# A change to a kernel

A Trainium2 kernel in raw Bass. Each change is traced through the code before it is run; then its result is given, and at the end why.

## The inputs

From the reference program:

~~~python
kernel_name = 'mk_hybrid_d1_jaxref_r8_0af0e0'
~~~

The reference program's inputs, by name, type and shape:

~~~text
L0_attn_a_x: float32 [2, 2048, 128]
L0_attn_a_w_a: float32 [128, 128]
L0_attn_a_w_x: float32 [128, 128]
L0_attn_a_w_out: float32 [128, 64]
L0_attn_a_mat_v_real: float32 [64, 64]
L0_attn_a_mat_v_imag: float32 [64, 64]
L0_attn_a_last_hidden_real: float32 [64]
L0_attn_a_last_hidden_imag: float32 [64]
L0_attn_b_W_qkv: float32 [384, 128]
L0_attn_b_W_out: float32 [128, 128]
L0_ffn_norm_weight: float32 [128]
L0_ffn_router_weight: float32 [16, 128]
L0_ffn_router_bias: float32 [16]
L0_ffn_fc1_weight: float32 [16, 512, 128]
L0_ffn_fc1_bias: float32 [16, 512]
L0_ffn_fc2_weight: float32 [16, 128, 512]
L0_ffn_fc2_bias: float32 [16, 128]
~~~

## The kernel

This version passes the check below. Parts that the changes do not touch are left out, as marked.

~~~python
from contextlib import ExitStack
import concourse.bass as bass
from concourse import mybir
F32 = mybir.dt.float32
BF16 = mybir.dt.bfloat16
F16 = mybir.dt.float16
I32 = mybir.dt.int32
U32 = mybir.dt.uint32
ALU = mybir.AluOpType
ACT = mybir.ActivationFunctionType
AX = mybir.AxisListType
P = 128
EPS = 1e-5
class Count:
    def __init__(self, engine, sem):
        self.engine, self.sem, self.n = engine, sem, 0
    def did(self, instruction):
        instruction.then_inc(self.sem, 1)
        self.n += 1
    def settle(self):
        self.engine.wait_ge(self.sem, self.n)
    def step(self, instruction):
        self.did(instruction)
        self.settle()
def build(nc, x, wa, wx, wo, vr, vi, vrT, viT, h0r, h0i, wqkvT, woutT, nw, rwT, rb, f1T, f1b, f2T, f2b, out):
    NB, LT, D = x.shape
    INNER = vr.shape[0]
    NTOK = NB * LT
    NT = NTOK // P
    TPG = 4
    NG = NT // TPG
    GW = TPG * P
    NK = LT // GW
    LEVELS = LT.bit_length() - 1
    NE = rwT.shape[1]
    NF = f1T.shape[2]
    FT = NF // P
    CAP = NTOK // NE
    TW = D + NE
# ... lines 40 to 46 stand in the diff
            return ctx.enter_context(nc.sbuf_tensor(name, shape, dt))
        def sem(name):
            return ctx.enter_context(nc.semaphore(name))
        ps = ctx.enter_context(nc.psum_tensor("ps", [P, 8, GW], F32))
        xs = sb("xs", [P, NT, D])
        xT = sb("xT", [P, NTOK])
        tb = sb("tb", [P, NT, TW])
        tbf = tb[:, :, :].rearrange("p a b -> p (a b)")
        ident = sb("ident", [P, P])
        ones = sb("ones", [P, P])
        bst = sb("bst", [P, NT, 6])
        sd = sb("sd", [P, 8, NT])
# ... lines 59 to 65 stand in the diff
        XX = sb("XX", [P, 2, P])
# ... lines 67 to 73 stand in the diff
        def carve(n):
            off[0] += n
            return arena[:, off[0] - n:off[0]]
        av = carve(2 * LT).rearrange("p (c t) -> p c t", c=2)
        lev = carve(2 * LT).rearrange("p (c t) -> p c t", c=2)
        SS = carve(2 * LT).rearrange("p (c t) -> p c t", c=2)
        XC = carve(2 * (LT + 1)).rearrange("p (c t) -> p c t", c=2)
        sq = carve(4 * GW).rearrange("p (c t) -> p c t", c=4)
        assert off[0] <= 18440
# ... lines 83 to 88 stand in the diff
        f2w = sb("f2w", [P, NE, FT, D])
        b1 = sb("b1", [P, NE, FT])
        nwc = sb("nwc", [P, 1])
        rwp = sb("rwp", [P, 2, 32])
        rbc = sb("rbc", [P, 1])
        same = sb("same", [P, P], F16)
        before = sb("before", [P, P], F16)
# ... lines 96 to 103 stand in the diff
        tku = tk[:, :].bitcast(U32)
        cn = sb("cn", [P, 4], F16)
        idx = sb("idx", [P, 2 * NE], U32)
        zero = tbf[:, 3000:3000 + TPG * AW]
        off[0] = 0
        L = carve(GW)
        cnt = carve(GW)
        csg = carve(GW)
        exs = carve(GW)
        lesum = carve(2 * NE)
        rinv = carve(NT)
# ... lines 115 to 120 stand in the diff
        xeT = carve(2 * CAP).rearrange("p (r s) -> p r s", r=2)
        hT = carve(2 * FT * CAP).rearrange("p (r f s) -> p r f s", r=2, f=FT)
        yv = carve(2 * 2 * AW).rearrange("p (r h w) -> p r h w", r=2, h=2)
        b2 = carve(NE * D).rearrange("p (e d) -> p e d", e=NE)
        assert off[0] <= 18440
        HD = 8
# ... lines 127 to 132 left out
        off[0] = 0
# ... lines 134 to 141 left out
        wb_in = sem("wb_in")
        vpad_zero = sem("vpad_zero")
        b8_ready = sem("b8_ready")
        q_prod, q_min, q_exp, q_ready, q4_ready = (sem(n) for n in ("q_prod", "q_min", "q_exp", "q_ready", "q4_ready"))
        k_prod, k_min, k_exp, k_ready = (sem(n) for n in ("k_prod", "k_min", "k_exp", "k_ready"))
        v_prod, v_ready, kt_prod, kt_ready = (sem(n) for n in ("v_prod", "v_ready", "kt_prod", "kt_ready"))
        qz_ready, den_prod, den_ready = (sem(n) for n in ("qz_ready", "den_prod", "den_ready"))
        sc_prod, sc_masked, num_prod, num_used, s_upd = (sem(n) for n in ("sc_prod", "sc_masked", "num_prod", "num_used", "s_upd"))
        fin_prod, x3_ready = sem("fin_prod"), sem("x3_ready")
        wf_in = [sem(f"wf_in{q}") for q in range(4)]
# ... lines 152 to 158 stand in the diff
        cand_ready, cnt_ready, seg16, seg_diff, onehot, slots_ready, idx_ready = (
            sem(n) for n in ("cand_ready", "cnt_ready", "seg16", "seg_diff", "onehot", "slots_ready", "idx_ready"))
# ... lines 161 to 166 stand in the diff
        w_in = sem("w_in")
        stored = sem("stored")
        consts = sem("consts")
        dstep, pstep, gstep = sem("dstep"), sem("pstep"), sem("gstep")
        vp_ready, root_ready = sem("vp_ready"), sem("root_ready")
        normed, transposed, xT_ready = sem("normed"), sem("transposed"), sem("xT_ready")
        nw_sq, nw_norm, nw_Y, nw_Z, nw_X, nw_new = (sem(s) for s in ("nw_sq", "nw_norm", "nw_Y", "nw_Z", "nw_X", "nw_new"))
# ... lines 174 to 182 stand in the diff
        def _(sp):
            for t, src in ((RT[0:64, 0:64], vrT), (RT[64:128, 64:128], vrT), (RT[0:64, 64:128], viT), (RT[64:128, 0:64], viT),
                           (Rm[0:64, 0:64], vr), (Rm[64:128, 64:128], vr), (Rm[0:64, 64:128], vi), (Rm[64:128, 0:64], vi)):
                sp.dma_start(t, src).then_inc(inv_in, 16)
            for g in [b * NK + k for k in range(NK) for b in range(NB)]:
                b, k = divmod(g, NK)
                sp.dma_start(xs[:, g * TPG:(g + 1) * TPG, :],
                             x[b, k * GW:(k + 1) * GW, :].rearrange("(t p) d -> p t d", p=P)).then_inc(x_in[g], 16)
            sp.dma_start(waT[:, 0:2, :], wa).then_inc(wab_in, 16)
            sp.dma_start(waT[:, 2:4, :], wx).then_inc(wab_in, 16)
# ... lines 193 to 201 stand in the diff
                sp.dma_start(rbc[c * NE:(c + 1) * NE, :], rb).then_inc(fb_in, 16)
            sp.dma_start(wqkv[:, :, :], wqkvT.rearrange("d (i n) -> d i n", i=3)).then_inc(wb_in, 16)
            sp.dma_start(wou[:, :], woutT).then_inc(wb_in, 16)
            sp.wait_ge(consts, 2)
            for i in range(2):
                sp.dma_start(rwp[:, i, i * NE:(i + 1) * NE], rwT).then_inc(router_in, 16)
            for q in range(4):
                e = slice(4 * q, 4 * q + 4)
                sp.dma_start(f1w[:, e, :], f1T[:, e, :]).then_inc(wf_in[q], 16)
# ... lines 211 to 218 stand in the diff
                sp.wait_ge(tab_ready, f + 1)
                for q in range(4):
                    t = slice(8 * q, 8 * q + 8)
                    sp.dma_start(tab[f][q * 1024:(q + 1) * 1024, :].rearrange("(t p) w -> p t w", p=P), tb[:, t, :]
                                 ).then_inc(tab_stored, 16)
                sp.wait_ge(cnt_ready, f + 1)
                sp.dma_start(cntd[f][:, :], cnt).then_inc(cnt_stored, 16)
                sp.wait_ge(cnt_stored, 16 * (f + 1))
# ... lines 227 to 236 stand in the diff
                b, k = divmod(g, NK)
                sp.wait_ge(x_ready, NG + g + 1)
                sp.dma_start(out[b, k * GW:(k + 1) * GW, :].rearrange("(t p) d -> p t d", p=P),
                             xs[:, g * TPG:(g + 1) * TPG, :]).then_inc(stored, 16)
            sp.wait_ge(stored, 16 * NG)
        @block.gpsimd
        def _(pool):
            G = Count(pool, gstep)
            G.did(pool.memset(ident[:, :], 0.0))
            G.did(pool.memset(ones[:, :], 1.0))
            G.settle()
            for t, fill in ((ident[:, :], 1.0),):
# ... lines 249 to 254 stand in the diff
            G.did(pool.memset(ione[:, 0:31], 1))
            G.did(pool.memset(ione[:, 31:32], 0))
            G.did(pool.memset(ish[:, 31:32], 0))
# ... lines 258 to 271 left out
            G.step(pool.affine_select(out=b8, in_=ones[:, :].rearrange("p (j e) -> p j e", e=HD), compare_op=ALU.is_ge, fill=0.0,
                                      base=0, pattern=[[-HD, P // HD], [0, HD]], channel_multiplier=1))
# ... lines 274 to 277 left out
            lo = 0
            A = av
            for lv in range(1, LEVELS):
# ... lines 281 to 288 left out
                pool.tensor_tensor(B[:, 0, :], t1[:, 0, :], t2[:, 1, :], ALU.subtract).then_inc(lev_ready, 1)
                pool.tensor_tensor(B[:, 1, :], t1[:, 1, :], t2[:, 0, :], ALU.add).then_inc(lev_ready, 1)
                pool.wait_ge(lev_ready, 2 * lv)
# ... lines 292 to 298 stand in the diff
                    if e >= RX:
                        pool.wait_ge(y_ready, f * NE + e - RX + 1)
                    for h in range(2):
# ... lines 302 to 305 left out
                for e in range(RX - 1):
                    gather(e)
                for e in range(NE):
# ... lines 309 to 321 stand in the diff
            feed(1)
        @block.scalar
        def _(act):
            act.wait_ge(inv_in, 16 * 8)
            nc.scalar.activation(Zm[:, :], Rm[:, :], ACT.Square, accum_out=nrm[:, 0:1]).then_inc(nw_sq, 1)
            def root(run):
                act.wait_ge(vp_ready, run + 1)
                nc.scalar.activation(s_rt, s_vp, ACT.Sqrt).then_inc(root_ready, 1)
            def keep_xT(run, n, g):
                act.wait_ge(transposed, run * NG + n + 1)
                nc.scalar.activation(xT[:, g * GW:(g + 1) * GW], ps[:, 6 + n % 2, :], ACT.Copy).then_inc(xT_ready, 1)
            root(0)
            def squares(k):
                act.wait_ge(projected, k + 1)
                if k >= 1:
                    act.wait_ge(mag_ready, k)
# ... lines 338 to 343 stand in the diff
                nc.scalar.activation(rt2, mag, ACT.Sqrt).then_inc(rooted, 1)
            for k in range(NK):
                for b in range(NB):
                    keep_xT(0, 2 * k + b, b * NK + k)
                if k >= 1:
                    squares(k - 1)
            squares(NK - 1)
            def feed(f):
                run = 1 + 2 * f
                root(run)
                act.wait_ge(fb_in, 16 * (2 + NCH))
                for n in range(NG):
                    act.wait_ge(transposed, run * NG + n + 1)
                    nc.scalar.activation(xT[:, n * GW:(n + 1) * GW], ps[:, 6 + n % 2, :], ACT.Copy, scale=nwc[:, 0:1]
                                         ).then_inc(xT_ready, 1)
                act.wait_ge(exp_in, f + 1)
                nc.scalar.activation(exs, exs, ACT.Exp).then_inc(exped, 1)
                for e in range(NE):
# ... lines 362 to 365 left out
                    for t in range(FT):
                        last = nc.scalar.activation(hT[:, e % 2, t, :],
# ... lines 368 to 374 left out
            for n in range(NG):
# ... lines 376 to 388 left out
                for i in range(4):
                    last = nc.scalar.activation(dst[:, :, i, HD * i:HD * i + HD], src[:, :, i, :], ACT.Copy)
# ... lines 391 to 394 left out
                for i in range(4):
                    last = nc.scalar.activation(Q4[:, r, i, :], qn[:, r, :], ACT.Copy, scale=rowm[:, i:i + 1])
# ... lines 397 to 401 left out
        def _(pe):
            pe.wait_ge(consts, 1)
            def transposes(run, n, tiles):
                pe.wait_ge(normed, run * NG + n + 1)
                if run * NG + n >= 2:
                    pe.wait_ge(xT_ready, run * NG + n - 1)
                for t in range(TPG):
                    last = nc.tensor.transpose(ps[:, 6 + n % 2, t * P:(t + 1) * P], tiles(t), ident[:, :])
# ... lines 410 to 464 stand in the diff
                for n in range(NG):
                    transposes(run, n, lambda t: tb[:, n * TPG + t, 0:D])
                pe.wait_ge(router_in, 32)
                pe.wait_ge(xT_ready, run * NG + NG)
                for i in range(2):
                    for c in range(4):
                        g = 2 * c + i
                        last = nc.tensor.matmul(ps[32 * c:32 * c + 32, 0, :], rwp[:, i, :], xT[:, g * GW:(g + 1) * GW],
                                                start=(i == 0), stop=(i == 1), skip_group_check=True)
                last.then_inc(logit_prod, 1)
                pe.wait_ge(logit_ready, f + 1)
# ... lines 476 to 484 stand in the diff
                pe.wait_ge(counted, f * NCOUNT + NR + 2)
                nc.tensor.matmul(ps[:, 2, 3:4], before[:, :], cn[:, 3:4], start=True, stop=True).then_inc(totalled, 1)
                pe.wait_ge(seg16, f + 1)
                nc.tensor.matmul(ps[:, 3, :], differ[:, :], cs16, start=True, stop=True).then_inc(seg_diff, 1)
                pe.wait_ge(onehot, f + 1)
                for h in range(2):
                    for e in range(NE):
                        last = nc.tensor.matmul(ps[:, 4 + h, e * 32:e * 32 + 32], G16[:, e, h * P:(h + 1) * P],
                                                cd16[:, e * 32:e * 32 + 32], start=True, stop=True)
                last.then_inc(slots_ready, 1)
                pe.wait_ge(idx_ready, f + 1)
                def turn(e):
# ... lines 497 to 500 left out
                    for h in range(2):
                        last = nc.tensor.transpose(ps[:, 4 + e % 2, h * P:(h + 1) * P],
# ... lines 503 to 505 left out
                for e in range(NE + 1):
# ... lines 507 to 509 left out
                    if e < NE:
# ... lines 511 to 515 left out
                        for t in range(FT):
                            last = nc.tensor.matmul(ps[:, 2 * (e % 2) + t // 2, (t % 2) * CAP:(t % 2 + 1) * CAP],
                                                    f1w[:, e, t * P:(t + 1) * P], xeT[:, e % 2, :], start=True, stop=True)
                        last.then_inc(h_prod, 1)
                    if e >= 1:
# ... lines 521 to 524 left out
                        for h in range(2):
                            for t in range(FT):
                                last = nc.tensor.matmul(ps[:, 6 + m % 2, h * P:(h + 1) * P], hT[:, m % 2, t, h * P:(h + 1) * P],
# ... lines 528 to 530 left out
            def use(i, n):
                r, cols = n % 2, slice(n * GW, (n + 1) * GW)
                if i == 0:
# ... lines 534 to 538 left out
                    for t in range(TPG):
                        last = nc.tensor.transpose(ps[:, 6, t * P:(t + 1) * P], stage[:, r * TPG + t, :], ident[:, :])
# ... lines 541 to 576 left out
            def numerator(T):
                n, t = divmod(T, TPG)
                r, bank, first = n % 2, 4 + T % 2, T % (NT // NB) == 0
# ... lines 580 to 599 left out
            for T in range(NT):
# ... lines 601 to 609 left out
                if t == 3:
# ... lines 611 to 613 left out
                    for j in range(TPG):
                        last = nc.tensor.matmul(ps[:, 7, j * P:(j + 1) * P], On[:, n % 2, j * P:(j + 1) * P], wou[:, :],
                                                start=True, stop=True)
                    last.then_inc(fin_prod, 1)
            feed(1)
        @block.vector
        def _(dve):
# ... lines 621 to 630 stand in the diff
                V.step(tt(s_mean, bst[:, :, 1], bst[:, :, 4], ALU.add))
                V.did(nc.vector.tensor_scalar(s_mean, s_mean, 0.5, None, ALU.mult))
# ... lines 633 to 638 stand in the diff
                V.step(tt(s_q, s_q, s_vp, ALU.mult))
                V.step(nc.vector.tensor_scalar(s_q, s_q, -0.5, 1.5, ALU.mult, ALU.add))
                V.step(tt(s_r, s_r, s_q, ALU.mult))
            def normalise(run, n, g, dst):
                for t in range(TPG):
                    j = g * TPG + t
                    last = nc.vector.tensor_scalar(dst(t), xs[:, j, :], s_mean[:, j:j + 1], s_r[:, j:j + 1],
                                                   ALU.subtract, ALU.mult)
                last.then_inc(normed, 1)
# ... lines 648 to 653 stand in the diff
            V.did(nc.vector.tensor_scalar(aI[:, 1, :], ident[:, :], 2.0, None, ALU.mult))
            dve.wait_ge(nw_norm, 1)
            V.step(nc.vector.tensor_scalar(nrm[:, 1:2], ps[:, 5, 0:1], 0.5, None, ALU.mult))
# ... lines 657 to 672 stand in the diff
            V.did(nc.vector.tensor_copy(BD[lo_, 1, lo_], XX[lo_, 1, hi_]))
# ... lines 674 to 711 stand in the diff
                V.step(tt(t2, ci.to_broadcast([P, 2, n]), q, ALU.mult))
                to = t1 if add_to else o
# ... lines 714 to 717 left out
                else:
                    V.did(tt(to[:, 0, :], t1[:, 0, :], t2[:, 1, :], ALU.subtract))
                    V.step(tt(to[:, 1, :], t1[:, 1, :], t2[:, 0, :], ALU.add))
# ... lines 721 to 735 stand in the diff
            for lv in range(1, LEVELS):
                s, n = 1 << lv, LT >> (lv + 1)
                dve.wait_ge(lev_ready, 2 * lv)
                A = lev[:, :, lv_at[lv]:lv_at[lv] + 2 * n]
# ... lines 740 to 744 left out
            for lv in range(LEVELS - 2, -1, -1):
                s, n = 1 << lv, (LT >> (lv + 1)) - 1
                A = lev[:, :, lv_at[lv]:lv_at[lv] + 2 * (n + 1)] if lv else av
                for c0 in range(0, n, GW):
                    w = min(GW, n - c0)
# ... lines 750 to 774 stand in the diff
                ts(L, ps[:, 0, :], rbc[:, 0:1], None, ALU.add).then_inc(logit_ready, 1)
                dve.wait_ge(logit_T, f + 1)
# ... lines 777 to 781 left out
                tt(ex, lt, over(smx), ALU.subtract).then_inc(exp_in, 1)
                M, cand, neg, thr, lo, hi = (tku[:, i:i + 1] for i in range(6))
                basis, flip = tku[:, 10:11], tku[:, 11:12]
                junk = gt
# ... lines 786 to 792 stand in the diff
                V.step(nc.vector.reciprocal(smx, smx))
                for q in range(TPG):
                    prob = tt(tb[:, q::TPG, D:TW], ex[:, q * NCH:(q + 1) * NCH, :], over(smx)[:, q * NCH:(q + 1) * NCH, :], ALU.mult)
                prob.then_inc(tab_ready, 1)
                dve.wait_ge(totalled, base + 1)
# ... lines 798 to 813 stand in the diff
                V.step(ts(cand, lo, 16, None, ALU.logical_shift_right))
                V.step(tt(hi, hi, cand, ALU.add))
                V.did(ts(lo, lo, 0xFFFF, None, ALU.bitwise_and))
                V.step(ts(hi, hi, 16, None, ALU.logical_shift_left))
                V.step(tt(thr, hi, lo, ALU.bitwise_or))
                T = thr.bitcast(F32)
                V.did(ts(gt, L, T, None, ALU.is_gt, ALU.add, accum_out=cn[:, 1:2]))
                ts(eq, L, T, None, ALU.is_equal, ALU.add, accum_out=cn[:, 2:3]).then_inc(counted, 1)
                dve.wait_ge(counted, base + NR + 1)
# ... lines 823 to 859 left out
                for e in range(NE):
                    n = f * NE + e
                    if e + 1 < NE:
# ... lines 863 to 869 stand in the diff
                    for h in range(2):
                        V.did(ts(y[:, h, 0:D], y[:, h, 0:D], XE[:, e % RX, h, D + e:D + e + 1], None, ALU.mult))
# ... lines 872 to 878 stand in the diff
                    for j in range(g * TPG, (g + 1) * TPG):
                        last = stt(xs[:, j, :], tb[:, j, 0:D], rinv[:, j:j + 1], xs[:, j, :], ALU.mult, ALU.add)
                    last.then_inc(x_ready, 1)
# ... lines 882 to 924 left out
            def take_numerator(T):
                n, t = divmod(T, TPG)
                r, bank, cols = n % 2, 4 + T % 2, slice(t * P, (t + 1) * P)
# ... lines 928 to 971 left out
def kernel(**inputs):
# ... lines 973 to 977 left out
    E, F, _ = i["ffn_fc1_weight"].shape
# ... lines 979 to 1002 left out
~~~

## The check

Each version is built for the chip and then run in the instruction-level simulator with its race detector on. The run must end, and the outputs must be finite and agree with the reference within bounds. A version can fail by a data race, a semaphore race, a deadlock, NaN or inf, wrong values, a read of memory that it has not written, or a refusal by the build. The simulator fills memory that was never written with NaN and refuses most reads of bytes that still belong to an earlier tile. The race detector takes semaphore waits and drains, with what follows from them, as order. Queue order serves between TensorE's matmuls and transposes, except in the row-tile case below; on another engine it does not order a compute instruction's write after an earlier compute instruction's read, whatever the distance. It also counts as data races, when nothing orders them, two engines on one PSUM bank and 32-partition quadrant, reads included; two matmuls from different row tiles of one tiling mode into one bank and quadrant; and two Pool instructions in which different Q7 cores both read or both write the same 16 partitions, the cores being counted from each operand's start partition. A wait on an engine's compute instruction covers its earlier compute instructions. Most reads of SBUF or PSUM bytes last written under another tensor's name are refused, padding included.

## Change 1, to the kernel above

~~~diff
--- before.py
+++ after.py
@@ -40,7 +40,7 @@
     AW = D + 1
     NCH = P // NE
     tab = [nc.dram_tensor(f"tab{f}", [NTOK, TW], F32).ap() for f in range(2)]
-    acc = [nc.dram_tensor(f"acc{f}", [NTOK, AW], F32).ap() for f in range(2)]
+    acc = [[nc.dram_tensor(f"acc{f}{i}", [NTOK, AW], F32).ap() for i in range(2)] for f in range(2)]
     cntd = [nc.dram_tensor(f"cntd{f}", [P, GW], F32).ap() for f in range(2)]
     with ExitStack() as ctx:
         def sb(name, shape, dt=F32):
@@ -59,7 +59,6 @@
         s_mean, s_w, s_vp, s_rt, s_r, s_q, s_d = (sd[:, i, :] for i in range(7))
         stage = sb("stage", [P, 2 * TPG, D])
         waT = sb("waT", [P, 4, INNER])
-        woT = sb("woT", [P, D])
         VV = sb("VV", [INNER, 4, INNER])
         RT = sb("RT", [P, P])
         Rm = sb("Rm", [P, P])
@@ -67,7 +66,6 @@
         Zm = sb("Zm", [P, P])
         aI = sb("aI", [P, 2, P])
         BD = sb("BD", [P, 3, P])
-        MT = sb("MT", [P, 2, D])
         nrm = sb("nrm", [P, 4])
         arena = sb("arena", [P, 18440])
         off = [0]
@@ -83,6 +81,7 @@
         mag = tbf[:, 0:2 * GW].rearrange("p (c t) -> p c t", c=2)
         rt2 = tbf[:, 2 * GW:4 * GW].rearrange("p (c t) -> p c t", c=2)
         rec = tbf[:, 4 * GW:5 * GW]
+        MB = tbf[:, 3600:3600 + 3 * 2 * D].rearrange("p (i b d) -> p i b d", i=3, b=NB)
         T1 = sq[:, 0:2, :]
         T2 = sq[:, 2:4, :]
         f1w = sb("f1w", [P, NE, NF])
@@ -96,8 +95,8 @@
         differ = sb("differ", [P, P], F16)
         srow = sb("srow", [P, CAP], F16)
         scol = sb("scol", [P, 2])
-        bits = sb("bits", [P, 32], U32)
-        nb = sb("nb", [P, 32], U32)
+        bits = sb("bits", [P, 48], U32)
+        nb = sb("nb", [P, 48], U32)
         ione = sb("ione", [P, 32], U32)
         ish = sb("ish", [P, 32], U32)
         tk = sb("tk", [P, 16])
@@ -115,6 +114,7 @@
         smx = carve(NT)
         gt, eq = (carve(GW // 2).bitcast(F16) for _ in range(2))
         cs16, cd16 = (carve(GW // 2).bitcast(F16) for _ in range(2))
+        acc1 = arena[:, off[0]:off[0] + NT * AW].rearrange("p (t w) -> p t w", w=AW)
         G16 = carve(NE * CAP // 2).bitcast(F16).rearrange("p (e s) -> p e s", e=NE)
         RX = 4
         XE = carve(RX * 2 * TW).rearrange("p (r h w) -> p r h w", r=RX, h=2)
@@ -152,7 +152,7 @@
         router_in, b2_in, fb_in = sem("router_in"), sem("b2_in"), sem("fb_in")
         zeroed, tab_stored, cnt_stored, seg_in = sem("zeroed"), sem("tab_stored"), sem("cnt_stored"), sem("seg_in")
         xe_in = [sem(f"xe_in{r}") for r in range(RX)]
-        scattered = sem("scattered")
+        scattered = [sem(f"scattered{i}") for i in range(2)]
         acc_in = [sem(f"acc_in{g}") for g in range(NG)]
         logit_prod, logit_T, logit_ready, exp_in, exped, tab_ready = (sem(n) for n in ("logit_prod", "logit_T", "logit_ready", "exp_in", "exped", "tab_ready"))
         counted, totalled = sem("counted"), sem("totalled")
@@ -161,6 +161,7 @@
         xe_T, xeT_ready, h_prod, h_ready, y_prod, y_ready, x_ready = (
             sem(n) for n in ("xe_T", "xeT_ready", "h_prod", "h_ready", "y_prod", "y_ready", "x_ready"))
         NR = 32
+        BITS = 10
         NCOUNT = NR + 2
         x_in = [sem(f"x_in{g}") for g in range(NG)]
         wab_in, inv_in, wo_in, h0_in = sem("wab_in"), sem("inv_in"), sem("wo_in"), sem("h0_in")
@@ -174,9 +175,11 @@
         bd_ready, mt_prod, mt_ready = sem("bd_ready"), sem("mt_prod"), sem("mt_ready")
         projected, squared, mag_ready, rooted, proj_used = (sem(s) for s in ("projected", "squared", "mag_ready", "rooted", "proj_used"))
         u_ready, u_used, s_ready = sem("u_ready"), sem("u_used"), sem("s_ready")
-        lev_ready = sem("lev_ready")
+        lev_ready, raw_ready = sem("lev_ready"), sem("raw_ready")
         ao_ready, x1_ready = sem("ao_ready"), sem("x1_ready")
-        N_WIDE, N_LAST = 18, 7
+        N_WIDE, N_LAST = 18, 6
+        HALVES = 2 * (N_WIDE + N_LAST)
+        AT_NORM, AT_STEP, AT_COEF = 12, 6, 18
         WA, WB = 3.5, 3.5 * 3.5 / 4
         block = ctx.enter_context(nc.Block())
         @block.sync
@@ -193,9 +196,11 @@
             for b in range(NB):
                 sp.dma_start(XC[64 * b:64 * b + 64, 0, 0:1], h0r).then_inc(h0_in, 16)
                 sp.dma_start(XC[64 * b:64 * b + 64, 1, 0:1], h0i).then_inc(h0_in, 16)
-                sp.dma_start(woT[64 * b:64 * b + 64, :], wo).then_inc(wo_in, 16)
             for i in range(4):
                 sp.dma_start(VV[:, i, :], vr if i < 2 else vi).then_inc(wo_in, 16)
+            sp.wait_ge(consts, 2)
+            for b in range(NB):
+                sp.dma_start(MB[64 * b:64 * b + 64, 2, b, :], wo).then_inc(wo_in, 16)
             sp.dma_start(nwc[:, :], nw).then_inc(fb_in, 16)
             sp.dma_start(b1[:, :, :], f1b).then_inc(fb_in, 16)
             for c in range(NCH):
@@ -211,8 +216,9 @@
                 sp.dma_start(f2w[:, e, :, :], f2T[:, e, :, :]).then_inc(wf_in[q], 16)
             for f in range(2):
                 for g in range(NG):
-                    sp.dma_start(acc[f][g * GW:(g + 1) * GW, :].rearrange("(p r) w -> p (r w)", r=TPG), zero
-                                 ).then_inc(zeroed, 16)
+                    for i in range(2):
+                        sp.dma_start(acc[f][i][g * GW:(g + 1) * GW, :].rearrange("(p r) w -> p (r w)", r=TPG), zero
+                                     ).then_inc(zeroed, 16)
             def feed(f):
                 sp.wait_ge(x1_ready if f == 0 else x3_ready, NG)
                 sp.dma_start(b2[:, :, :], f2b.partition_broadcast(P)).then_inc(b2_in, 16)
@@ -227,10 +233,12 @@
                 for c in range(NCH):
                     sp.dma_start(csg[c * NE:(c + 1) * NE, :].rearrange("q (e t) -> q e t", e=NE),
                                  cntd[f][c * NE:(c + 1) * NE, :].rearrange("e (q t) -> q e t", q=NE)).then_inc(seg_in, 16)
-                sp.wait_ge(scattered, 32 * NE * (f + 1))
+                for i in range(2):
+                    sp.wait_ge(scattered[i], 32 * NE // 2 * (f + 1))
                 for g in range(NG):
-                    sp.dma_start(tb[:, g * TPG:(g + 1) * TPG, 0:AW],
-                                 acc[f][g * GW:(g + 1) * GW, :].rearrange("(t p) w -> p t w", p=P)).then_inc(acc_in[g], 16)
+                    for i, to in enumerate((tb[:, g * TPG:(g + 1) * TPG, 0:AW], acc1[:, g * TPG:(g + 1) * TPG, :])):
+                        sp.dma_start(to, acc[f][i][g * GW:(g + 1) * GW, :].rearrange("(t p) w -> p t w", p=P)
+                                     ).then_inc(acc_in[g], 16)
             feed(0)
             feed(1)
             for g in range(NG):
@@ -249,6 +257,7 @@
                 pool.affine_select(out=t, in_=t, compare_op=ALU.not_equal, fill=fill, base=0,
                                    pattern=[[-1, P]], channel_multiplier=1).then_inc(consts, 1)
             pool.memset(zero, 0.0)
+            pool.memset(MB, 0.0)
             pool.memset(rwp[:, :, :], 0.0).then_inc(consts, 1)
             pool.wait_ge(consts, 2)
             G.did(pool.memset(same[:, :], 0.0))
@@ -292,7 +301,7 @@
                 A = B
             def feed(f):
                 pool.wait_ge(tab_stored, 16 * 4 * (f + 1))
-                pool.wait_ge(zeroed, 16 * NG * 2)
+                pool.wait_ge(zeroed, 16 * NG * 4)
                 def gather(e):
                     if e == 0:
                         pool.wait_ge(idx_ready, f + 1)
@@ -309,13 +318,13 @@
                     if e + RX - 1 < NE:
                         gather(e + RX - 1)
                     pool.wait_ge(y_ready, f * NE + e + 1)
-                    if f * NE + e >= 1:
-                        pool.wait_ge(scattered, 32 * (f * NE + e))
+                    if f * NE + e >= 2:
+                        pool.wait_ge(scattered[e % 2], 32 * ((f * NE + e) // 2))
                     for h in range(2):
                         i = h * NE + e
-                        pool.indirect_dma_start(out=acc[f], out_offset=bass.IndirectOffsetOnAxis(ap=idx[:, i:i + 1], axis=0),
+                        pool.indirect_dma_start(out=acc[f][e % 2], out_offset=bass.IndirectOffsetOnAxis(ap=idx[:, i:i + 1], axis=0),
                                                 in_=yv[:, e % 2, h, :], in_offset=None, compute_op=ALU.add
-                                                ).then_inc(scattered, 16)
+                                                ).then_inc(scattered[e % 2], 16)
             feed(0)
             pool.wait_ge(x_ready, NG)
             pool.memset(vpad, 0.0).then_inc(vpad_zero, 1)
@@ -338,6 +347,8 @@
                 for q in range(4):
                     last = nc.scalar.activation(sq[:, q, :], ps[:, q, :], ACT.Square)
                 last.then_inc(squared, 1)
+                nc.scalar.activation(av[:, :, k * GW:(k + 1) * GW], ps[:, 0:2, :], ACT.Copy)
+                nc.scalar.activation(XC[:, :, 1 + k * GW:1 + (k + 1) * GW], ps[:, 2:4, :], ACT.Copy).then_inc(raw_ready, 1)
                 act.wait_ge(mag_ready, k + 1)
                 if k >= 1:
                     act.wait_ge(proj_used, k)
@@ -410,55 +421,63 @@
                 last.then_inc(transposed, 1)
             pe.wait_ge(nw_sq, 1)
             nc.tensor.matmul(ps[:, 5, 0:1], ones[:, :], nrm[:, 0:1], start=True, stop=True).then_inc(nw_norm, 1)
-            with pe.Fori(0, N_WIDE + N_LAST) as i:
-                pe.wait_ge(nw_new, i + 1)
-                nc.tensor.matmul(ps[:, 5, 0:P], RT[:, :], XX[:, 0, :], start=True, stop=True).then_inc(nw_Y, 1)
-                pe.wait_ge(nw_Z, i + 1)
-                nc.tensor.matmul(ps[:, 4, 0:P], XX[:, 1, :], Zm[:, :], start=True, stop=True)
-                nc.tensor.matmul(ps[:, 4, P:2 * P], Zm[:, :], XX[:, 1, :], start=True, stop=True).then_inc(nw_X, 1)
-            pe.wait_ge(wab_in, 32)
+            done = [0]
+            def inverse(upto):
+                while done[0] < min(upto, HALVES):
+                    i, half = divmod(done[0], 2)
+                    if half == 0:
+                        pe.wait_ge(nw_new, i + 1)
+                        nc.tensor.matmul(ps[:, 5, 0:P], RT[:, :], XX[:, 0, :], start=True, stop=True).then_inc(nw_Y, 1)
+                    else:
+                        pe.wait_ge(nw_Z, i + 1)
+                        nc.tensor.matmul(ps[:, 4, 0:P], XX[:, 1, :], Zm[:, :], start=True, stop=True)
+                        nc.tensor.matmul(ps[:, 4, P:2 * P], Zm[:, :], XX[:, 1, :], start=True, stop=True).then_inc(nw_X, 1)
+                    done[0] += 1
             for k in range(NK):
                 for b in range(NB):
+                    inverse(AT_NORM + 2 + AT_STEP * k + b)
+                    if k == 0 and b == 0:
+                        pe.wait_ge(wab_in, 32)
                     transposes(0, 2 * k + b, lambda t: stage[:, b * TPG + t, :])
                 for b in range(NB):
                     pe.wait_ge(xT_ready, 2 * k + b + 1)
                 if k >= 1:
-                    pe.wait_ge(proj_used, k)
+                    pe.wait_ge(raw_ready, k)
                 for q in range(4):
+                    if q == 2:
+                        inverse(AT_NORM + 4 + AT_STEP * k)
                     for b in range(NB):
                         last = nc.tensor.matmul(ps[64 * b:64 * b + 64, q, :], waT[:, q, :],
                                                 xT[:, (b * NK + k) * GW:(b * NK + k + 1) * GW], start=True, stop=True)
                 last.then_inc(projected, 1)
+            inverse(HALVES)
             pe.wait_ge(wo_in, 16 * (2 + 4))
-            nc.tensor.matmul(ps[:, 6, 0:D], VV[:, 0:2, :].rearrange("p a b -> p (a b)"), woT[0:64, :], start=True, stop=True)
-            nc.tensor.matmul(ps[:, 6, D:2 * D], VV[:, 2:4, :].rearrange("p a b -> p (a b)"), woT[0:64, :],
+            pe.wait_ge(xT_ready, NG)
+            nc.tensor.matmul(ps[:, 6, 0:D], VV[:, 0:2, :].rearrange("p a b -> p (a b)"), MB[0:64, 2, 0, :], start=True, stop=True)
+            nc.tensor.matmul(ps[:, 6, D:2 * D], VV[:, 2:4, :].rearrange("p a b -> p (a b)"), MB[0:64, 2, 0, :],
                              start=True, stop=True).then_inc(mt_prod, 1)
             pe.wait_ge(bd_ready, 1)
             pe.wait_ge(h0_in, 16 * 4)
+            pe.wait_ge(mt_ready, 1)
             for k in range(NK):
-                if k >= 1:
-                    pe.wait_ge(u_used, k)
+                bank = 4 + 2 * (k % 2)
+                if k >= 2:
+                    pe.wait_ge(u_used, k - 1)
+                pe.wait_ge(proj_used, k + 1)
                 xr, xi = XC[:, 0, k * GW:(k + 1) * GW], XC[:, 1, k * GW:(k + 1) * GW]
-                if k == 0:
-                    pe.wait_ge(proj_used, NK)
-                nc.tensor.matmul(ps[:, 4, :], BD[:, 0, :], xr, start=True, stop=False)
-                nc.tensor.matmul(ps[:, 4, :], BD[:, 2, :], xi, start=False, stop=True)
-                nc.tensor.matmul(ps[:, 5, :], BD[:, 1, :], xr, start=True, stop=False)
-                nc.tensor.matmul(ps[:, 5, :], BD[:, 0, :], xi, start=False, stop=True).then_inc(u_ready, 1)
-            pe.wait_ge(mt_ready, 1)
-            pe.wait_ge(s_ready, 1)
-            for k in range(NK):
-                if k >= 2:
-                    pe.wait_ge(x1_ready, 2 * (k - 1))
-                for t in range(TPG):
-                    at = k * GW + t * P
-                    for i in range(3):
-                        for b in range(NB):
-                            r = slice(64 * b, 64 * b + 64)
-                            lhs = (SS[r, 0, at:at + P], SS[r, 1, at:at + P], XC[r, 0, at + 1:at + 1 + P])[i]
-                            rhs = (MT[r, 0, :], MT[r, 1, :], woT[r, :])[i]
-                            last = nc.tensor.matmul(ps[:, 2 * b + k % 2, t * P:(t + 1) * P], lhs, rhs,
-                                                    start=(i == 0), stop=(i == 2))
+                nc.tensor.matmul(ps[:, bank, :], BD[:, 0, :], xr, start=True, stop=False)
+                nc.tensor.matmul(ps[:, bank, :], BD[:, 2, :], xi, start=False, stop=True)
+                nc.tensor.matmul(ps[:, bank + 1, :], BD[:, 1, :], xr, start=True, stop=False)
+                nc.tensor.matmul(ps[:, bank + 1, :], BD[:, 0, :], xi, start=False, stop=True).then_inc(u_ready, 1)
+            for n in range(2 * NK):
+                pe.wait_ge(s_ready, 1 if n < NK else 2)
+                if n >= 4:
+                    pe.wait_ge(x1_ready, n - 3)
+                for t in range(2):
+                    at = (2 * n + t) * P
+                    for i, lhs in enumerate((SS[:, 0, at:at + P], SS[:, 1, at:at + P], XC[:, 0, at + 1:at + 1 + P])):
+                        last = nc.tensor.matmul(ps[:, n % 4, t * 2 * D:(t + 1) * 2 * D], lhs,
+                                                MB[:, i, :, :].rearrange("p b d -> p (b d)"), start=(i == 0), stop=(i == 2))
                 last.then_inc(ao_ready, 1)
             def feed(f):
                 run = 1 + 2 * f
@@ -476,9 +495,14 @@
                 for q in range(TPG):
                     last = nc.tensor.transpose(ps[:, 1, q * P:(q + 1) * P], L[:, q * P:(q + 1) * P], ident[:, :])
                 last.then_inc(logit_T, 1)
-                with pe.Fori(0, NR) as r:
+                def total(r):
                     pe.wait_ge(counted, r + (f * NCOUNT + 1))
                     nc.tensor.matmul(ps[:, 2, 0:1], same[:, :], cn[:, 0:1], start=True, stop=True).then_inc(totalled, 1)
+                total(0)
+                total(1)
+                with pe.Fori(0, NR - 2, BITS) as r:
+                    for j in range(BITS):
+                        total(r + (j + 2))
                 pe.wait_ge(counted, f * NCOUNT + NR + 1)
                 nc.tensor.matmul(ps[:, 2, 1:2], same[:, :], cn[:, 1:2], start=True, stop=True)
                 nc.tensor.matmul(ps[:, 2, 2:3], before[:, :], cn[:, 2:3], start=True, stop=True).then_inc(totalled, 1)
@@ -621,10 +645,16 @@
             V = Count(dve, dstep)
             def tt(o, a, b, op):
                 return nc.vector.tensor_tensor(o, a, b, op)
+            def ts(o, a, s1, s2, op0, op1=None, **kw):
+                if op1 is None:
+                    return nc.vector.tensor_scalar(o, a, s1, s2, op0, **kw)
+                return nc.vector.tensor_scalar(o, a, s1, s2, op0, op1, **kw)
+            def stt(o, a, s, b, op0, op1, **kw):
+                return nc.vector.scalar_tensor_tensor(o, a, s, b, op0, op1, **kw)
             def stats(g):
                 for t in range(TPG):
                     V.did(nc.vector.bn_stats(bst[:, g * TPG + t, :], xs[:, g * TPG + t, :]))
-            def scales(run, mul, eps):
+            def scales(run, mul, eps, between=lambda: None):
                 V.settle()
                 V.did(tt(s_d, bst[:, :, 1], bst[:, :, 4], ALU.subtract))
                 V.did(tt(s_w, bst[:, :, 2], bst[:, :, 5], ALU.add))
@@ -633,6 +663,7 @@
                 V.step(tt(s_d, s_d, s_d, ALU.mult))
                 V.step(nc.vector.scalar_tensor_tensor(s_w, s_d, P / 4.0, s_w, ALU.mult, ALU.add))
                 nc.vector.tensor_scalar(s_vp, s_w, mul / P, eps, ALU.mult, ALU.add).then_inc(vp_ready, 1)
+                between()
                 dve.wait_ge(root_ready, run + 1)
                 V.step(nc.vector.reciprocal(s_r, s_rt))
                 V.step(tt(s_q, s_r, s_r, ALU.mult))
@@ -648,6 +679,7 @@
             dve.wait_ge(inv_in, 16 * 8)
             dve.wait_ge(nw_sq, 1)
             dve.wait_ge(consts, 1)
+            V.did(nc.vector.memset(BD[:, :, :], 0.0))
             V.did(nc.vector.tensor_scalar(Rm[0:64, 64:128], Rm[0:64, 64:128], -1.0, None, ALU.mult))
             V.did(nc.vector.tensor_scalar(RT[64:128, 0:64], RT[64:128, 0:64], -1.0, None, ALU.mult))
             V.did(nc.vector.tensor_scalar(aI[:, 0, :], ident[:, :], WA / WB, None, ALU.mult))
@@ -657,16 +689,63 @@
             V.step(nc.vector.reciprocal(nrm[:, 2:3], nrm[:, 1:2]))
             nc.vector.tensor_scalar(XX[:, 0, :], RT[:, :], nrm[:, 2:3], None, ALU.mult)
             nc.vector.tensor_scalar(XX[:, 1, :], Rm[:, :], nrm[:, 2:3], None, ALU.mult).then_inc(nw_new, 1)
-            for lo, n, which, grow in ((0, N_WIDE, 0, WB), (N_WIDE, N_LAST, 1, 1.0)):
-                with dve.Fori(0, n) as i:
-                    dve.wait_ge(nw_Y, i + (lo + 1))
-                    nc.vector.scalar_tensor_tensor(Zm[:, :], ps[:, 5, 0:P], -1.0, aI[:, which, :], ALU.mult, ALU.add
-                                                   ).then_inc(nw_Z, 1)
-                    dve.wait_ge(nw_X, i + (lo + 1))
-                    nc.vector.tensor_scalar(XX[:, :, :].rearrange("p a b -> p (a b)"), ps[:, 4, 0:2 * P], grow, None, ALU.mult
-                                            ).then_inc(nw_new, 1)
+            done = [0]
+            def inverse(n=1):
+                for _ in range(n):
+                    if done[0] == HALVES:
+                        return
+                    i, half = divmod(done[0], 2)
+                    if half == 0:
+                        dve.wait_ge(nw_Y, i + 1)
+                        stt(Zm[:, :], ps[:, 5, 0:P], -1.0, aI[:, 0 if i < N_WIDE else 1, :], ALU.mult, ALU.add).then_inc(nw_Z, 1)
+                    else:
+                        dve.wait_ge(nw_X, i + 1)
+                        ts(XX[:, :, :].rearrange("p a b -> p (a b)"), ps[:, 4, 0:2 * P], WB if i < N_WIDE else 1.0, None, ALU.mult
+                           ).then_inc(nw_new, 1)
+                    done[0] += 1
+            order = [b * NK + k for k in range(NK) for b in range(NB)]
+            for g in order:
+                dve.wait_ge(x_in[g], 16)
+                stats(g)
+                inverse()
+            scales(0, 1.0, EPS, lambda: inverse())
+            inverse(AT_NORM - done[0])
+            assert done[0] == AT_NORM
+            def norm_a(k):
+                for b in range(NB):
+                    n = 2 * k + b
+                    if n >= 2:
+                        dve.wait_ge(transposed, n - 1)
+                    normalise(0, n, b * NK + k, lambda t: stage[:, b * TPG + t, :])
+                    inverse()
+            def coefficients(k):
+                assert done[0] >= min(HALVES, AT_NORM + 4 + AT_STEP * k), (done[0], k)
+                dve.wait_ge(squared, k + 1)
+                if k >= 1:
+                    dve.wait_ge(rooted, k)
+                nc.vector.tensor_tensor(mag, sq[:, 0:4:2, :], sq[:, 1:4:2, :], ALU.add).then_inc(mag_ready, 1)
+                inverse()
+                dve.wait_ge(mag_ready, k + 1)
+                V.step(nc.vector.tensor_scalar(rec, mag[:, 0, :], 1.0, None, ALU.add))
+                V.step(nc.vector.reciprocal(rec, rec))
+                inverse()
+                dve.wait_ge(rooted, k + 1)
+                dve.wait_ge(raw_ready, k + 1)
+                X = XC[:, :, 1 + k * GW:1 + (k + 1) * GW]
+                V.did(tt(X, X, rt2[:, 1:2, :].to_broadcast([P, 2, GW]), ALU.mult))
+                inverse()
+                V.step(tt(rec, rec, rt2[:, 0, :], ALU.mult))
+                A = av[:, :, k * GW:(k + 1) * GW]
+                tt(A, A, rec.rearrange("p (a t) -> p a t", a=1).to_broadcast([P, 2, GW]), ALU.mult).then_inc(proj_used, 1)
+                inverse()
+            norm_a(0)
+            for k in range(NK):
+                if k + 1 < NK:
+                    norm_a(k + 1)
+                inverse(min(HALVES, AT_COEF + AT_STEP * k) - done[0])
+                coefficients(k)
+            inverse(HALVES)
             dve.wait_ge(nw_new, N_WIDE + N_LAST + 1)
-            V.step(nc.vector.memset(BD[:, :, :], 0.0))
             lo_, hi_ = slice(0, 64), slice(64, 128)
             V.did(nc.vector.tensor_copy(BD[lo_, 0, lo_], XX[lo_, 1, lo_]))
             V.did(nc.vector.tensor_copy(BD[hi_, 0, hi_], XX[hi_, 1, hi_]))
@@ -674,38 +753,11 @@
             V.did(nc.vector.tensor_scalar(BD[hi_, 1, hi_], XX[hi_, 1, lo_], -1.0, None, ALU.mult))
             V.did(nc.vector.tensor_scalar(BD[lo_, 2, lo_], XX[lo_, 1, hi_], -1.0, None, ALU.mult))
             nc.vector.tensor_copy(BD[hi_, 2, hi_], XX[hi_, 1, lo_]).then_inc(bd_ready, 1)
-            order = [b * NK + k for k in range(NK) for b in range(NB)]
-            for g in order:
-                dve.wait_ge(x_in[g], 16)
-                stats(g)
-            scales(0, 1.0, EPS)
-            def norm_a(k):
-                for b in range(NB):
-                    n = 2 * k + b
-                    if n >= 2:
-                        dve.wait_ge(transposed, n - 1)
-                    normalise(0, n, b * NK + k, lambda t: stage[:, b * TPG + t, :])
-            def coefficients(k):
-                dve.wait_ge(squared, k + 1)
-                if k >= 1:
-                    dve.wait_ge(rooted, k)
-                nc.vector.tensor_tensor(mag, sq[:, 0:4:2, :], sq[:, 1:4:2, :], ALU.add).then_inc(mag_ready, 1)
-                dve.wait_ge(mag_ready, k + 1)
-                V.step(nc.vector.tensor_scalar(rec, mag[:, 0, :], 1.0, None, ALU.add))
-                V.step(nc.vector.reciprocal(rec, rec))
-                dve.wait_ge(rooted, k + 1)
-                V.did(tt(XC[:, :, 1 + k * GW:1 + (k + 1) * GW], ps[:, 2:4, :], rt2[:, 1:2, :].to_broadcast([P, 2, GW]), ALU.mult))
-                V.step(tt(rec, rec, rt2[:, 0, :], ALU.mult))
-                tt(av[:, :, k * GW:(k + 1) * GW], ps[:, 0:2, :],
-                   rec.rearrange("p (a t) -> p a t", a=1).to_broadcast([P, 2, GW]), ALU.mult).then_inc(proj_used, 1)
-            norm_a(0)
-            for k in range(NK):
-                if k + 1 < NK:
-                    norm_a(k + 1)
-                coefficients(k)
             dve.wait_ge(mt_prod, 1)
-            V.did(nc.vector.tensor_copy(MT[:, 0, :], ps[:, 6, 0:D]))
-            nc.vector.tensor_scalar(MT[:, 1, :], ps[:, 6, D:2 * D], -1.0, None, ALU.mult).then_inc(mt_ready, 1)
+            for b, r in enumerate((lo_, hi_)):
+                V.did(nc.vector.tensor_copy(MB[r, 0, b, :], ps[r, 6, 0:D]))
+                last = nc.vector.tensor_scalar(MB[r, 1, b, :], ps[r, 6, D:2 * D], -1.0, None, ALU.mult)
+            last.then_inc(mt_ready, 1)
             def times(cr, ci, n, q, o, add_to):
                 t1, t2 = T1[:, :, 0:n], T2[:, :, 0:n]
                 V.did(tt(t1, cr.to_broadcast([P, 2, n]), q, ALU.mult))
@@ -721,15 +773,14 @@
             for k in range(NK):
                 H = GW // 2
                 dve.wait_ge(u_ready, k + 1)
-                dve.wait_ge(proj_used, NK)
+                dve.wait_ge(proj_used, k + 1)
                 e, o = slice(k * GW, (k + 1) * GW, 2), slice(k * GW + 1, (k + 1) * GW, 2)
-                U = ps[:, 4:6, :]
+                U = ps[:, 4 + 2 * (k % 2):6 + 2 * (k % 2), :]
                 times(av[:, 0:1, e], av[:, 1:2, e], H, U[:, :, 0::2], SS[:, :, e], False)
                 v = mag[:, :, 0:H]
-                V.step(tt(v, SS[:, :, e], U[:, :, 1::2], ALU.add))
-                dve.sem_inc(u_used, 1) if False else None
+                tt(v, SS[:, :, e], U[:, :, 1::2], ALU.add).then_inc(u_used, 1)
+                dve.wait_ge(u_used, k + 1)
                 times(av[:, 0:1, o], av[:, 1:2, o], H, v, SS[:, :, o], False)
-                nc.vector.tensor_copy(nrm[:, 3:4], nrm[:, 2:3]).then_inc(u_used, 1)
             lv_at = [0] * (LEVELS + 1)
             for lv in range(2, LEVELS):
                 lv_at[lv] = lv_at[lv - 1] + (LT >> (lv - 1))
@@ -750,25 +801,19 @@
                     q = SS[:, :, 2 * s - 1 + c0 * 2 * s::2 * s][:, :, 0:w]
                     o = SS[:, :, 3 * s - 1 + c0 * 2 * s::2 * s][:, :, 0:w]
                     times(A[:, 0:1, 2 * c0 + 2::2][:, :, 0:w], A[:, 1:2, 2 * c0 + 2::2][:, :, 0:w], w, q, o, True)
-            nc.vector.tensor_copy(nrm[:, 3:4], nrm[:, 2:3]).then_inc(s_ready, 1)
-            for k in range(NK):
-                dve.wait_ge(ao_ready, k + 1)
-                for b in range(NB):
-                    g = b * NK + k
-                    row = xs[:, g * TPG:(g + 1) * TPG, :].rearrange("p t d -> p (t d)")
-                    tt(row, row, ps[:, 2 * b + k % 2, :], ALU.add).then_inc(x1_ready, 1)
-                    dve.wait_ge(x1_ready, 2 * k + b + 1)
-                    stats(g)
-            def ts(o, a, s1, s2, op0, op1=None, **kw):
-                if op1 is None:
-                    return nc.vector.tensor_scalar(o, a, s1, s2, op0, **kw)
-                return nc.vector.tensor_scalar(o, a, s1, s2, op0, op1, **kw)
-            def stt(o, a, s, b, op0, op1, **kw):
-                return nc.vector.scalar_tensor_tensor(o, a, s, b, op0, op1, **kw)
+                    if lv == 0:
+                        nc.vector.tensor_copy(nrm[:, 3:4], nrm[:, 2:3]).then_inc(s_ready, 1)
+            for n in range(2 * NK):
+                dve.wait_ge(ao_ready, n + 1)
+                row = xs[:, :, :].rearrange("p (b j) d -> p b j d", b=NB)[:, :, 2 * n:2 * n + 2, :]
+                tt(row, row, ps[:, n % 4, :].rearrange("p (t b d) -> p b t d", t=2, b=NB), ALU.add).then_inc(x1_ready, 1)
+                dve.wait_ge(x1_ready, n + 1)
+                for j in (2 * n, 2 * n + 1, NT // 2 + 2 * n, NT // 2 + 2 * n + 1):
+                    V.did(nc.vector.bn_stats(bst[:, j, :], xs[:, j, :]))
             def feed(f):
                 run = 1 + 2 * f
                 scales(run, 1.0 + EPS, EPS * EPS)
-                dve.wait_ge(zeroed, 16 * NG * 2)
+                dve.wait_ge(zeroed, 16 * NG * 4)
                 for g in range(NG):
                     normalise(run, g, g, lambda t: tb[:, g * TPG + t, 0:D])
                 dve.wait_ge(logit_prod, f + 1)
@@ -786,7 +831,7 @@
                 base = f * NCOUNT
                 dve.wait_ge(consts, 3)
                 if f == 0:
-                    V.step(tt(bits[:, :], ione[:, :], ish[:, :], ALU.logical_shift_left))
+                    V.step(tt(bits[:, 0:32], ione[:, :], ish[:, :], ALU.logical_shift_left))
                 ts(junk, L, 0.0, None, ALU.is_ge, ALU.add, accum_out=cn[:, 0:1]).then_inc(counted, 1)
                 dve.wait_ge(exped, f + 1)
                 V.step(nc.vector.tensor_reduce(smx, ex, AX.X, ALU.add))
@@ -798,16 +843,20 @@
                 V.step(ts(neg, ps[:, 2, 0:1], CAP - 0.5, None, ALU.is_lt))
                 V.step(ts(M, neg, 31, None, ALU.logical_shift_left))
                 V.did(tt(cand, M, bits[:, 0:1], ALU.bitwise_or))
-                V.step(tt(nb[:, :], bits[:, :], neg.to_broadcast([P, 32]), ALU.mult))
-                with dve.Fori(0, NR - 1) as r:
+                V.step(tt(nb[:, 0:32], bits[:, 0:32], neg.to_broadcast([P, 32]), ALU.mult))
+                def bit(r, at):
                     ts(junk, L, cand.bitcast(F32), None, ALU.is_ge, ALU.add, accum_out=cn[:, 0:1]).then_inc(counted, 1)
                     tt(basis, M, nb[:, bass.ds(r, 1)], ALU.bitwise_or).then_inc(cand_ready, 1)
-                    dve.wait_ge(totalled, r + (base + 2))
+                    dve.wait_ge(totalled, at + (base + 2))
                     stt(flip, ps[:, 2, 0:1], CAP - 0.5, bits[:, bass.ds(r, 1)], ALU.is_ge, ALU.mult).then_inc(cand_ready, 1)
-                    dve.wait_ge(cand_ready, r * 4 + (f * 4 * (NR - 1) + 2))
+                    dve.wait_ge(cand_ready, at * 4 + (f * 4 * (NR - 1) + 2))
                     stt(cand, basis, flip, bits[:, bass.ds(r + 1, 1)], ALU.bitwise_xor, ALU.bitwise_or).then_inc(cand_ready, 1)
                     tt(M, basis, flip, ALU.bitwise_xor).then_inc(cand_ready, 1)
-                    dve.wait_ge(cand_ready, r * 4 + (f * 4 * (NR - 1) + 4))
+                    dve.wait_ge(cand_ready, at * 4 + (f * 4 * (NR - 1) + 4))
+                bit(0, 0)
+                with dve.Fori(0, NR - 2, BITS) as r:
+                    for j in range(BITS):
+                        bit(r + (j + 1), r + (j + 1))
                 V.did(ts(lo, M, 0xFFFF, None, ALU.bitwise_and))
                 V.step(ts(hi, M, 16, None, ALU.logical_shift_right))
                 V.step(tt(lo, lo, neg, ALU.add))
@@ -863,7 +912,7 @@
                         keep_xe(e + 1)
                     dve.wait_ge(y_prod, n + 1)
                     if n >= 2:
-                        dve.wait_ge(scattered, 32 * (n - 1))
+                        dve.wait_ge(scattered[e % 2], 32 * (n // 2))
                     y = yv[:, e % 2, :, :]
                     V.step(tt(y[:, :, 0:D], ps[:, 6 + e % 2, 0:2 * P].rearrange("p (h d) -> p h d", h=2),
                               b2[:, e:e + 1, :].to_broadcast([P, 2, D]), ALU.add))
@@ -872,7 +921,8 @@
                     nc.vector.tensor_copy(y[:, :, D:AW], XE[:, e % RX, :, D + e:D + e + 1]).then_inc(y_ready, 1)
                 for g in range(NG):
                     t = slice(g * TPG, (g + 1) * TPG)
-                    dve.wait_ge(acc_in[g], 16 * (f + 1))
+                    dve.wait_ge(acc_in[g], 32 * (f + 1))
+                    V.step(tt(tb[:, t, 0:AW], tb[:, t, 0:AW], acc1[:, t, :], ALU.add))
                     gs = tb[:, t, D:AW].rearrange("p t a -> p (t a)")
                     V.step(stt(rinv[:, t], gs, 0.0, gs, ALU.is_equal, ALU.add))
                     V.step(nc.vector.reciprocal(rinv[:, t], rinv[:, t]))
~~~

### Trace

1. The diff, in order.
- `acc` becomes two DRAM tensors per feed.
- `woT` and `MT` go; `MB` is a view of `tbf` columns 3600:4368.
- `bits`, `nb` widen to 48 words; `acc1` is an arena view of NT*AW columns.
- `scattered` becomes two semaphores; `BITS = 10`; `raw_ready` is new.
- `N_LAST` 7 to 6, `HALVES` = 48, `AT_NORM, AT_STEP, AT_COEF = 12, 6, 18`.
- SP: `wo` goes into `MB` after `consts` 2; twice the zeroing; acc reloads into `tb` and `acc1`.
- Pool: memset of `MB`; `zeroed` 16*NG*4; scatter by parity.
- ACT: raw copies of PSUM banks 0 to 3 into `av` and `XC`, `raw_ready`.
- PE: the inverse loop becomes half-steps placed among transposes and projections; u alternates banks 4,5 and 6,7; output matmuls use block-diagonal `MB`; `total(r)` is unrolled by 10.
- DVE: half-steps among stats, norms and coefficients; `u_used`, `s_ready`, x1 and bit loops change; acc sums are added.

2. Sizes. `tb[:, t, :]` in four slices of 8, each 1024 rows of `tab`, gives NT = 32, NTOK = 4096. The 64-partition halves give NB = 2, so LT = 2048, NK = 4, NG = 8. The indexed columns fit AW = 129, TW = 144 with NE = 16, CAP = 256.

3. `MB`: does it collide in `tb`? `tbf` has 4608 columns; `mag`, `rt2`, `rec` take 0:2560, `zero` 3000:3516, `MB` 3600:4368. The memset precedes the `rwp` memset that raises `consts` to 2, and SP waits for 2 before writing `wo`. PE waits `wo_in` 96 = 16*(2+4) and `mt_ready`. The zeros, `wo` and the two DVE products are all written before PE reads them.

4. Numbering of the half-steps. DVE half 2i waits `nw_Y` i+1 and raises `nw_Z` to i+1; DVE half 2i+1 waits `nw_X` i+1 and raises `nw_new` to i+2. PE half 2i waits `nw_new` i+1; PE half 2i+1 waits `nw_Z` i+1. So PE half h needs DVE half h-1, and DVE half h needs PE half h.

5. DVE start. Eight `inverse()` in the `order` loop do halves 0 to 7, `scales` does 8, and `inverse(AT_NORM - done[0])` does 9 to 11. Meanwhile PE is in `inverse(14)` for k = 0, b = 0, and serves halves 0 to 11 with no other wait. Does `scales` block? `root(0)` on ACT needs only `vp_ready` 1, so that closes.

6. First trips.
- DVE `norm_a(0)`: normalise n = 0, half 12, normalise n = 1, half 13; done = 14.
- PE: halves up to 13, transposes n = 0; `inverse(15)` gives half 14, transposes n = 1.
- DVE `norm_a(1)`: `transposed` 1, normalise n = 2, half 14; `transposed` 2, normalise n = 3, half 15; done = 16.
- PE: `xT_ready` 1 and 2 from ACT's first two `keep_xT`, projections q = 0, 1, then `inverse(12+4+0)` gives half 15; q = 2, 3, `projected` = 1. Done = 16.
Each wait is met here.

7. Next on DVE: `inverse(min(HALVES, AT_COEF + AT_STEP * k) - done[0])` with k = 0 is `inverse(2)`, halves 16 and 17. PE has entered k = 1, b = 0, `inverse(AT_NORM + 2 + AT_STEP * k + b)` = `inverse(20)`, so it must do halves 16, 17, 18, 19 before transposes n = 2. Halves 16 and 17 pass on both sides. PE half 18 (i = 9) waits `nw_new` 10: the initial increment plus nine from DVE halves 1, 3, ..., 17 makes 10, so it issues. PE half 19 waits `nw_Z` >= 10. DVE halves 0, 2, ..., 16 have given 9; the tenth comes from DVE half 18.

8. Where is DVE half 18? `coefficients(0)` passes its assert (18 >= 16), then `dve.wait_ge(squared, k + 1)` with k = 0, then writes `mag`, and only then calls `inverse()`. Half 18 therefore stands behind `squared` 1. Can ACT give `squared` 1 without PE?

9. ACT's loop is unchanged: for each k two `keep_xT(0, 2 * k + b, ...)`, then `if k >= 1: squares(k - 1)`. So `squares(0)` follows `keep_xT(0, 2, ...)` and `keep_xT(0, 3, ...)`. The first of these does `act.wait_ge(transposed, run * NG + n + 1)` = 3. `transposed` stands at 2, and its third increment is transposes n = 2 on PE, behind PE half 19. The cycle is: PE at `nw_Z` 10, DVE at `squared` 1, ACT at `transposed` 3. `projected` = 1 does not help, since ACT has not reached that wait.

10. Could another engine raise one of the three? `nw_Z` is raised only by DVE's half 0 branch, `squared` only inside `squares`, `transposed` during run 0 only by PE's `transposes`. The ACT queue is strict FIFO by the Trainium skill (the PSUM page), and each sequencer blocks on its own wait, so nothing later overtakes. In the old code the whole inverse ran before the transposes and no such edge existed. The cycle holds whatever the timing.

11. Iteration count: does 24 instead of 25 spoil values? A value t in [0.4375, 1] after the wide phase has error at most 0.5625, and six squarings give 0.5625^64, near 1e-16. No loss there.

12. Scatter parity. At m = f*NE+e, earlier scatters of the same parity number m//2, each adding 32, matching `32 * ((f * NE + e) // 2)`; SP waits 256*(f+1). `zeroed` totals 32 DMAs, 512 = 16*8*4. `acc_in` gets 32 per feed. `acc1` begins at column 3168 and ends at 7296, over `G16`, `XE`, `xeT` and part of `hT`; all their readers precede the last `y_ready`, hence the scatters SP waits for.

13. Scan end: at lv 0 the chunks are c0 = 0 and 512, giving `s_ready` 1 and 2. The first writes `SS` indices 2 to 1024, and n < 4 reads below 1024. The second writes from 1026. Disjoint. The bit loop does 1 + 30 = 31 bits on DVE and 2 + 30 = 32 totals on PE, equal to NR.

14. Weighing: the places of steps 3 and 11 to 13 close, but the three-engine cycle of steps 7 to 10 is met in the first coefficient trip, on every schedule, before any of those later regions runs. The forecast is a hang, with PE waiting for `nw_Z` 10, DVE for `squared` 1 and ACT for `transposed` 3.

Verdict before the run: it deadlocks (chance of passing: 3 in 100).

### Result

The version deadlocked.

~~~text
DeadlockException: Deadlock detected!
simulate(): machine quiescent with 28 timeline(s) still parked — deadlock:
  core 0 I-137: parked on SemWait { wait: SyncWait { sync_type: semaphore, id: 216, ant_name: Some("x1_ready"), wait_mode: sem_ge_imm, wait_value: Some(8), wait_reg: None }, receive_overhead_ns: 0 }
  core 0 I-1394: parked on SemWait { wait: SyncWait { sync_type: semaphore, id: 199, ant_name: Some("nw_Z"), wait_mode: sem_ge_imm, wait_value: Some(10), wait_reg: None }, receive_overhead_ns: 29 }
  core 0 I-317: parked on SemWait { wait: SyncWait { sync_type: semaphore, id: 209, ant_name: Some("proj_used"), wait_mode: sem_ge_imm, wait_value: Some(4), wait_reg: None }, receive_overhead_ns: 8 }
  core 0 I-3963: parked on SemWait { wait: SyncWait { sync_type: semaphore, id: 206, ant_name: Some("squared"), wait_mode: sem_ge_imm, wait_value: Some(1), wait_reg: None }, receive_overhead_ns: 7 }
  core 0 I-867: parked on SemWait { wait: SyncWait { sync_type: semaphore, id: 194, ant_name: Some("transposed"), wait_mode: sem_ge_imm, wait_value: Some(3), wait_reg: None }, receive_overhead_ns: 8 }
[cut]
~~~

## Trying a fix

Steps 7 to 9 found this: the message parks PE at `nw_Z` 10, DVE at `squared` 1 and ACT at `transposed` 3. `AT_COEF = 18` sets it off; PE's `inverse(21)` before transposes n = 3 needs DVE halves through 19, hence 20. The listing is cut.

~~~diff
--- before.py
+++ after.py
@@ -180,5 +180,5 @@
         N_WIDE, N_LAST = 18, 6
         HALVES = 2 * (N_WIDE + N_LAST)
-        AT_NORM, AT_STEP, AT_COEF = 12, 6, 18
+        AT_NORM, AT_STEP, AT_COEF = 12, 6, 20
         WA, WB = 3.5, 3.5 * 3.5 / 4
         block = ctx.enter_context(nc.Block())
~~~

DVE now enters the coefficient trips with 20, 26, 32 and 38 halves done. PE needs 20, 26 and 32 before its second transpose of the following group, so `squared` can rise. The four halves inside each trip end at 24, 30, 36 and 42; the first two stay below PE's next transpose stops, 26 and 32. Buffers and totals do not change. The remaining risk is a race in a later region that the deadlock hid. Chance of passing: 88 in 100.

The patched version passed the check.

The run confirms that the deadlock is gone and that no fault it hid shows; the patched version was not run on a chip. The patch cures the fault: two more inverse halves stand before each coefficient trip, so DVE can feed PE up to the transposes. It keeps the whole change and gives up only having those two halves later. Lowering PE's `AT_NORM + 2` by two would serve by the same count, untested.

## Why change 1 failed

The rule comes from the code: each engine's stream blocks at its wait, so a half that PE needs before a transpose must not stand on DVE behind a wait that this transpose feeds through ACT.

In the earlier kernel, PE and DVE both ran all inverse iterations before the transposes and norms.

A chip would hang as well: the debugging page of the Trainium skill names unsatisfiable semaphore waits as a cause. Not run.

The trace in hindsight. The forecast of the trace was right, and steps 7 to 10 decided it. Only an aside in step 14 is too wide: it says the cycle is met before any of the regions of steps 3 and 11 to 13 runs, but the memset of `MB`, the `wo` loads, nine inverse iterations and the issue of the zeroing DMAs come before it. The verdict does not rest on that. The closed places of steps 3 and 11 to 13 recount correctly. The deadlocked run had issued the zeroing DMAs of step 12, since SP is parked on `x1_ready` 8 behind them, and had done nine of the 24 inverse iterations of step 11; it reached neither the scatters and `acc` reloads nor anything of step 13. The patched version contains those lines unchanged and passed. The trace named no second fault.

To carry over. When one engine's work is cut into pieces placed between its other waits, list for each piece what its partner engine needs before its next signal, and follow that chain through third engines, those whose order was left unchanged included, over every loop trip whose counts differ.
